# A change to a kernel

A Trainium2 kernel in raw Bass. Each change is traced through the code before it is run; then its result is given, and at the end why.

## The inputs

From the reference program:

~~~python
kernel_name = 'mk_cond_resid_d4_seqx_r8_958dd9'
~~~

The reference program's inputs, by name, type and shape:

~~~text
x: float32 [128, 32, 256]
itok_B_1_198: int32 [128]
itok_Bx257_0_4111: int32 [128, 257]
itok_B_37_3939: int32 [128]
itok_B_0_6: int32 [128]
itok_B_0_7: int32 [128]
fside_8xS_0: float32 [8, 32]
L0_cond_weights: float32 [200, 32, 32]
L1_cond_Wq: float32 [256, 256]
L1_cond_Wk: float32 [128, 256]
L1_cond_Wv: float32 [128, 256]
L1_cond_Wo: float32 [256, 256]
L1_cond_q_norm_scale: float32 [32]
L1_cond_k_norm_scale: float32 [32]
L1_cond_k_blocks: float32 [4112, 4, 16, 32]
L1_cond_v_blocks: float32 [4112, 4, 16, 32]
L2_cond_W: float32 [256, 256]
L2_cond_A: float32 [8, 16, 256]
L2_cond_Bm: float32 [8, 256, 16]
L2_cond_scalings: float32 [8]
L3_cond_weights: float32 [8, 32, 32]
~~~

## The kernel

This version passes the check below. Parts that the changes do not touch are left out, as marked.

~~~python
import numpy as np
import concourse.bass as bass
from concourse import mybir
from contextlib import ExitStack
F32 = mybir.dt.float32
I32 = mybir.dt.int32
ALU = mybir.AluOpType
ACT = mybir.ActivationFunctionType
AX = mybir.AxisListType
P = 128
B, T, D = 128, 32, 256
ROWS = B * T
BPT = P // T
TILES = ROWS // P
G, GSZ, HD = 4, 2, 32
H = G * GSZ
QK = (H + G) * HD
KV = G * HD
BLK = 16
NBLK = 257
CACHE = 4112
WINDOW = 128
SCALE = 256.0 ** -0.5
EPS = 1e-6
THETA = 10000.0
ROW_G = BLK * HD
ROW_B = G * ROW_G
WS = 3
NW = B * WS
RS = 11
RSP = 12
KEYS = RS * BLK
KC = KEYS // 2
PH = 4
PB = B // PH
PROWS = PB * T
UROWS = PROWS // 2
PAIRS_ALL = ROWS // (2 * P)
OFFS = WINDOW + BLK - 2
BIG = 1 << 20
NEG = -1.0e30
RANK = 16
NAD = P // RANK
TP = NBLK + 15
NP = PB // 2
STEPS = NP + 3
UNIT_AT = NP // 2 + 3
PIECES = {0: (("y", 0),), 1: (("y", 1),), 2: (("lo", 0),), 3: (("x3", 0),), 4: (("l3", 0), ("x3", 1)),
          5: (("l3", 1), ("x3", 2)), 6: (("l3", 2), ("x3", 3)), 7: (("l3", 3),)}
TWO_PI_HI = 6.28125
TWO_PI_LO = float(2 * np.pi - 6.28125)
MAGIC = 12582912.0
PI = float(np.float32(3.1415925))
INV_FREQ = (np.float32(1.0) / np.float32(THETA) ** (np.arange(HD // 2, dtype=np.float32) / np.float32(HD // 2))).astype(np.float32)
def build(nc, a):
    ctx = ExitStack()
    with ctx:
        def sb(name, shape, dt=F32):
            return ctx.enter_context(nc.sbuf_tensor(name, shape, dt))
        def sem(name):
            return ctx.enter_context(nc.semaphore(name))
        def dram(name, shape, dt=F32):
            return nc.dram_tensor(name, shape, dt, kind="Internal").ap()
# ... lines 64 to 66 left out
        v_by_block = a["L1_cond_v_blocks"].rearrange("n g o d -> n (g o d)")
# ... lines 68 to 76 left out
        merged_v = dram("merged_v", [NW, ROW_B])
        v_keys = dram("v_keys", [PH, PB, RSP * ROW_B])
        v_keys_by_key = v_keys.rearrange("h b (k e) -> h k b e", e=KV)
        v_keys_by_slot = v_keys.rearrange("h b (u q e) -> h u b q e", u=3, q=4)
        k_slots = dram("k_slots", [2, B * RSP], I32)
        ident = sb("ident", [P, P])
        wqkv = sb("wqkv", [P, 2, 512])
# ... lines 84 to 88 left out
        spare = sb("spare", [P, 1024])
        w3_bd = sb("w3_bd", [P, 8, P])
        b3_all = sb("b3_all", [P, TILES])
        tables = sb("tables", [P, 2, TILES, HD])
# ... lines 93 to 101 left out
        slot_now = sb("slot_now", [P, 2 * 3], I32)
        kv_col = sb("kv_col", [P, 8], I32)
        cols = sb("cols", [P, 16])
        row_idx = sb("row_idx", [P, TILES], I32)
        w_idx = sb("w_idx", [P, WS], I32)
        idx_cols = sb("idx_cols", [P, 4], I32)
        arena = sb("arena", [P, 26112])
        rows_all = arena[:, 0:12288].rearrange("p (j e) -> p j e", j=WS)
        rows_kv = arena[:, 0:12288].rearrange("p (j o n e) -> p j n o e", j=WS, o=BLK, n=2)
        blk_k = arena[:, 12288:18432].rearrange("p (j e) -> p j e", j=WS)
        blk_v = arena[:, 18432:24576].rearrange("p (j e) -> p j e", j=WS)
        k_raw = arena[:, 0:6144].rearrange("p (u g o d) -> p u g o d", u=3, g=G, o=BLK)
        v_raw = [arena[:, at:at + 6144].rearrange("p (u e) -> p u e", u=3) for at in (6144, 0)]
        v_perm = [arena[:, at:at + 6144].rearrange("p (u e) -> p u e", u=3) for at in (17920, 6144)]
        kT = arena[:, 12288:17920].rearrange("p (b k) -> p b k", b=PB)
        vK = arena[:, 17920:26112].rearrange("p (c n d) -> p c n d", c=2, d=HD)
        ring = sb("ring", [P, 8032])
        stage = ring[:, 4608:5632]
        wq_n = stage[:, 0:512].rearrange("p (c n) -> p c n", c=2)
        wk_n = stage[:, 512:768]
        wv_n = stage[:, 768:1024]
        late = arena[:, 20480:22528]
        wo_n = late[:, 0:512].rearrange("p (c n) -> p c n", c=2)
        w_n = late[:, 512:1024].rearrange("p (c n) -> p c n", c=2)
        a_n = late[:, 1024:1280]
        wo_p = late[:, 1536:2048].rearrange("p (c h n) -> p c h n", c=2, h=GSZ)
# ... lines 128 to 161 left out
        n_idx_bc = sb("n_idx_bc", [P, B], I32)
        def cut(at, n):
            return ring[:, at:at + n]
        PAIR = 2 * P
        PAIRS = TILES // 2
# ... lines 167 to 171 left out
        def x1_stores(t, rounds):
            return 16 * len(range(t, rounds, 3))
# ... lines 174 to 196 left out
        PR = 4
# ... lines 198 to 210 left out
        q_heads = qT_ph[:, :, :].rearrange("p a b -> p (a b)")
        oT_ph = small[:, 0:GSZ * PROWS].rearrange("p (h r) -> p h r", h=GSZ)
        low = small[:, GSZ * PROWS:GSZ * PROWS + 512]
        bank = [ctx.enter_context(nc.psum_tensor(f"bank{i}", [P, 512], F32)) for i in range(8)]
        names = """weights_in qkv_in const_in table_in kv_in idx_in w0_gath w3_gath w0_eye w3_eye w0_out w3_out w0_in w3_in b3_in
            w0_clear w3_clear row_const tab_const pool_const ident_ready pool_step wtr_done wtr_moved w_eye dve_pre
            angles_ready act_pre dve_tab keys_out keys_back xt_in0 xt_in1 xt_in2 xt_in3 l0_done x1_ready x1_out0 x1_out1 x1_out2
            kv_done sq_done ms_done sqrt_done v_copied dve_a rows_ready reader_step rows_out
            key_step idx_sent idx_turned idx_ready base_sorted base_out rows_in0 rows_in1 rows_in2 k_spread v_spread
            x1_in0 x1_in1 x1_in2 x1_in3 q_done qsq_done
            qms_done qsqrt_done dve_q q_ready qtr_done qt_ready qt_out0 qt_out1 qt_out2 qt_out3 blk_in0 blk_in2
            merged_k_out merged_v_out slots_out slots_back q_in0 q_in1 x1_unit0 x1_unit1
            k_orig_in k_merged_in v_orig_in v_merged_in v_sorted v_stored v_part0 v_part1 v_part2 v_part3 slots_now k_sorted0 k_sorted1 ktr_done ktr_moved0 ktr_moved1 mask_ready s_done shifted_done exp_done inv_done norm_done pt_done pt_moved av_done
            o_moved0 o_moved1 y_done y_moved lo_done lo_moved x3_done x3_moved l3_done l3_moved out_done0 out_done1
            end_y_done end_y_moved end_lo_done end_lo_moved end_x3_done end_x3_moved0 end_x3_moved1 end_l3_done end_l3_moved0 end_l3_moved1""".split()
        S = {n: sem(n) for n in names}
        END_Y = (bank[5], bank[0])
        END_LO = (bank[6], bank[1])
        END_X3 = (bank[7], bank[2], bank[3], bank[4])
        END_L3 = (bank[5], bank[0], bank[6], bank[1])
        def end_rows(k):
            return slice(UROWS + UROWS // 2 * k, UROWS + UROWS // 2 * (k + 1))
        def end_tile(q):
            return slice(UROWS + P * q, UROWS + P * q + P)
        block = ctx.enter_context(nc.Block())
        def rounds(do, last):
            for r in range(last):
                do(r, r % 4, lambda lo, hi=99: lo <= r < hi)
        def phases(do):
            for ph in range(PH):
                do(ph, ph > 0, ph < PH - 1)
        AV_BANK = (bank[4], bank[7])
        def own_heads(b, g):
            return (oT_ph[HD * g:HD * g + HD, :, (b - 3) * T:(b + 1) * T].rearrange("p h (b t) -> p b h t", b=4),
                    AV_BANK[b // 4 % 2][HD * g:HD * g + HD, :].rearrange("p (b g h t) -> p b g h t", b=4, g=2, h=GSZ)[:, :, g % 2])
# ... lines 246 to 260 left out
        NWT = len(wtr)
        NQKV = 8
        BASE = (0, 2)
        SPREAD_AT = 5
        W3_AT = 6
        WTR_AT = 4
        @block.sync
        def _(sp):
            for dst, src in ((table_i[:, :], a["itok_Bx257_0_4111"]),
                             (kv_col[:, 0:1], a["itok_B_37_3939"].rearrange("(b o) -> b o", o=1))):
                sp.dma_start(dst, src).then_inc(S["table_in"], 16)
            lens = a["itok_B_37_3939"].rearrange("(o b) -> o b", o=1)
            sp.dma_start(kv_bc_i[:, 0, :], lens.broadcast_to([P, B])).then_inc(S["kv_in"], 16)
            for dst, src in ((wq_n, a["L1_cond_Wq"].rearrange("(c p) d -> p c d", p=P)),
                             (wk_n, a["L1_cond_Wk"]), (wv_n, a["L1_cond_Wv"])):
                sp.dma_start(dst, src).then_inc(S["qkv_in"], 16)
            sp.wait_ge(S["dve_tab"], 1)
            sp.dma_start(writer_keys.rearrange("(j b) -> b j", j=WS), wkey, allow_slow_non_contiguous=True).then_inc(S["keys_out"], 16)
            sp.wait_ge(S["keys_out"], 16)
            sp.dma_start(wkey_bc, writer_keys.rearrange("(o w) -> o w", o=1).broadcast_to([P, NW])).then_inc(S["keys_back"], 16)
            def load_rounds(to, r, n):
                sp.dma_start(to, x1_T[:, r:r + n].rearrange("p i c r -> p (i c r)")).then_inc(S[X1_IN[r]], 16)
# ... lines 283 to 314 left out
            def a2(r, s4, on):
                if r in (4, 6):
                    sp.wait_ge(S["q_done"], r - 2)
                    load_rounds(x1q_two[r // 2 - 2], r + 8, 2)
                if r == 3:
                    sp.wait_ge(S["w3_out"], 32)
                    sp.dma_start(b3_all[:, :], b3_by_b.rearrange("(i j) d -> (j d) i", j=BPT), allow_slow_non_contiguous=True).then_inc(S["b3_in"], 16)
                if on(6, PAIRS + 6):
                    here = r - 6
                    sp.wait_ge(S["qt_ready"], r - 5)
                    sp.dma_start(q_T[:, GSZ * PAIR * here:GSZ * PAIR * (here + 1)], qt[here % 4]).then_inc(S[f"qt_out{here % 4}"], 16)
# ... lines 326 to 328 left out
            def load_w3(ph):
                for j in range(BPT):
                    sp.dma_start(w3_bd[T * j:T * j + T, :, T * j:T * j + T],
                                 w3_by_b.rearrange("(i j) (t d) -> j t i d", j=BPT, d=T)[j][:, bass.ds(ph * 8, 8), :]
                                 ).then_inc(S["w3_in"], 16)
            def store(ph, i):
                sp.wait_ge(S["l3_moved"], 8 * ph + i + 1)
                sp.dma_start(out_rows[bass.ds(ph * PROWS + i * P, P), :], o_t[i % 2]).then_inc(S[f"out_done{i % 2}"], 16)
            def load_q(ph, half):
                sp.dma_start(q_heads[:, GSZ * UROWS * half:GSZ * UROWS * (half + 1)],
                             q_T[:, bass.ds(ph * (GSZ * PROWS) + half * (GSZ * UROWS), GSZ * UROWS)]).then_inc(S[f"q_in{half}"], 16)
            def load_x1(ph, half):
                at = (ph * PROWS + half * UROWS) // PAIR
                for c in range(2):
                    sp.dma_start(xT_ph[:, c, half * UROWS:(half + 1) * UROWS].rearrange("p (i r) -> p i r", i=2),
                                 x1_T[:, at:at + 2, c, :]).then_inc(S[f"x1_unit{half}"], 16)
            def load_values(ph, part, c):
                sp.dma_start(vK[0:KC, c, 32 * part:32 * part + 32, :].rearrange("p (b g) d -> p b (g d)", g=G),
                             v_keys_by_key[ph, c * KC:c * KC + KC, 8 * part:8 * part + 8, :]).then_inc(S[f"v_part{part}"], 16)
            def phase(ph, later, more):
                if later:
                    sp.wait_ge(S["x3_done"], 8 * ph - 4)
                    load_x1(ph, 0)
                    sp.wait_ge(S["av_done"], ph * PB)
                    load_values(ph, 2, 0)
                    for i in range(4, 8):
                        store(ph - 1, i)
                        if i < 7:
                            load_values(ph, *((2, 1), (3, 0), (3, 1))[i - 4])
                    sp.wait_ge(S["x3_done"], 8 * ph)
                    load_x1(ph, 1)
                    sp.wait_ge(S["l3_done"], 8 * ph)
                else:
                    for c in range(2):
                        load_values(0, 2, c)
                    load_x1(ph, 0)
                    for c in range(2):
                        load_values(0, 3, c)
                    load_x1(ph, 1)
                    sp.wait_ge(S["w3_clear"], 1)
                load_w3(ph)
                if more:
                    sp.wait_ge(S["s_done"], ph * PB + 25)
                    load_q(ph + 1, 0)
                    sp.wait_ge(S["v_stored"], 16 * 3 * (ph + 2))
                    load_values(ph + 1, 0, 0)
                for i in range(3):
                    store(ph, i)
                    if more:
                        load_values(ph + 1, *((0, 1), (1, 0), (1, 1))[i])
                if more:
                    sp.wait_ge(S["s_done"], ph * PB + PB)
                    load_q(ph + 1, 1)
                store(ph, 3)
            load_q(0, 0)
            sp.wait_ge(S["v_stored"], 16 * 3)
            for c in range(2):
                load_values(0, 0, c)
# ... lines 387 to 397 left out
        def _(pool):
            g = nc.gpsimd
            steps = [0]
            def link(ins):
                ins.then_inc(S["pool_step"], 1)
                steps[0] += 1
                pool.wait_ge(S["pool_step"], steps[0])
            g.iota(iota_row, pattern=[[1, NBLK]], base=0, channel_multiplier=0,
                   allow_small_or_imprecise_dtypes=True).then_inc(S["tab_const"], 1)
            g.memset(small[:, NBLK:TP], 0.0).then_inc(S["tab_const"], 1)
            g.iota(kv_col[:, 1:2], pattern=[[0, 1]], base=0, channel_multiplier=1).then_inc(S["pool_const"], 1)
# ... lines 409 to 421 left out
            g.iota(order_bc, pattern=[[1, WS], [WS, B]], base=1, channel_multiplier=0,
                   allow_small_or_imprecise_dtypes=True).then_inc(S["row_const"], 1)
            g.iota(own_w, pattern=[[1, WS]], base=1, channel_multiplier=WS,
                   allow_small_or_imprecise_dtypes=True).then_inc(S["row_const"], 1)
            g.iota(t_io, pattern=[[1, T]], base=0, channel_multiplier=0,
                   allow_small_or_imprecise_dtypes=True).then_inc(S["row_const"], 1)
            pool.wait_ge(S["dve_tab"], 1)
            pool.wait_ge(S["w0_in"], 16 * 2 * BPT)
# ... lines 430 to 439 left out
            for i, j in enumerate(BASE):
                pool.wait_ge(S[f"blk_in{j}"], 32)
                for n, blk in enumerate((blk_k, blk_v)):
                    g.tensor_copy(rows_kv[:, j, n, :, :].rearrange("p o (g d) -> p o g d", g=G),
                                  blk[:, j, :].rearrange("p (g o d) -> p o g d", g=G, o=BLK)).then_inc(S["base_sorted"], 1)
                pool.wait_ge(S["base_sorted"], 2 * i + 2)
                for to in ((j,), (j, 1))[i]:
                    pool.dma_start(block_rows_by_b[to], rows_all[:, j, :]).then_inc(S["base_out"], 16)
            pool.wait_ge(S["weights_in"], 16 * 5)
            for oc in range(2):
# ... lines 450 to 486 left out
            for j in range(WS):
                pool.wait_ge(S[f"rows_in{j}"], 16)
                g.tensor_copy(blk_v[:, j, :].rearrange("p (g o d) -> p g o d", g=G, o=BLK),
                              rows_kv[:, j, 1, :, :].rearrange("p o (g d) -> p g o d", g=G)).then_inc(S["v_spread"], 1)
                pool.wait_ge(S["v_spread"], j + 1)
                pool.dma_start(merged_v.rearrange("(b j) e -> j b e", j=WS)[j], blk_v[:, j, :]).then_inc(S["merged_v_out"], 16)
            pool.wait_ge(S["slots_back"], 32)
            pool.wait_ge(S["k_spread"], WS)
            def gather_one(dst, src, n, u, done):
                g.indirect_dma_start(dst, None, src, bass.IndirectOffsetOnAxis(ap=slot_now[:, 3 * n + u:3 * n + u + 1], axis=0),
                                     bounds_check=(CACHE, NW)[n] - 1, oob_is_err=False).then_inc(S[done], 16)
            def gather_keys(n, u):
                gather_one(k_raw[:, u].rearrange("p g o d -> p (g o d)"), (k_by_block, merged_k)[n], n, u, ("k_orig_in", "k_merged_in")[n])
            def gather_values(first, n, u):
                gather_one(v_raw[0 if first else 1][:, u], (v_by_block, merged_v)[n], n, u, ("v_orig_in", "v_merged_in")[n])
            def sort_values(ph, u):
                where = 1 if ph else 0
                g.tensor_copy(v_perm[where][:, u].rearrange("p (o g d) -> p g o d", o=BLK, g=G),
                              v_raw[where][:, u].rearrange("p (g o d) -> p g o d", g=G, o=BLK)).then_inc(S["v_sorted"], 1)
                pool.wait_ge(S["v_sorted"], 3 * ph + u + 1)
                pool.dma_start(v_keys_by_slot[ph, u], v_perm[where][:, u]).then_inc(S["v_stored"], 16)
            g.tensor_copy(slot_now[:, :], slot_idx[:, 0, :]).then_inc(S["slots_now"], 1)
            pool.wait_ge(S["slots_now"], 1)
            for u in range(3):
                gather_keys(0, u)
            for u in range(3):
                gather_values(True, 0, u)
            pool.wait_ge(S["k_orig_in"], 16 * 3)
            pool.wait_ge(S["merged_k_out"], 16 * WS)
            for u in range(3):
                gather_keys(1, u)
            pool.wait_ge(S["v_orig_in"], 16 * 3)
            pool.wait_ge(S["merged_v_out"], 16 * WS)
            for u in range(3):
                gather_values(True, 1, u)
            pool.wait_ge(S["v_merged_in"], 16 * 3)
            for u in range(3):
                sort_values(0, u)
            pool.wait_ge(S["qtr_done"], PAIRS)
            def phase(ph, later, more):
                for b in range(PB + 1):
                    if b < PB:
                        if b >= 8:
                            pool.wait_ge(S["shifted_done"], 2 * (ph * PB + b - 7))
                        elif later:
                            pool.wait_ge(S["shifted_done"], 2 * (ph * PB))
                        at = pool.value_load(mask_at[0:1, bass.ds(ph * PB + b, 1)], min_val=0, max_val=OFFS)
                        g.tensor_tensor(masks[b % 8], mask_wide[:, bass.ds(at, KEYS)],
                                        cols[:, 15:16].broadcast_to([P, KEYS]), op=ALU.add).then_inc(S["mask_ready"], 1)
                    if more and b >= 1:
                        if b == 1:
                            for half in range(2):
                                pool.wait_ge(S[f"k_sorted{half}"], 3 * ph + 3)
                            pool.wait_ge(S["v_merged_in"], 16 * 3 * (ph + 1))
                            g.tensor_copy(slot_now[:, :], slot_idx[:, ph + 1, :]).then_inc(S["slots_now"], 1)
                            pool.wait_ge(S["slots_now"], ph + 2)
                        if 4 <= b < 7:
                            gather_values(False, 0, b - 4)
                        if b == 9:
                            pool.wait_ge(S["v_orig_in"], 16 * 3 * (ph + 2))
                        if 9 <= b < 12:
                            gather_values(False, 1, b - 9)
                        if b == 14:
                            pool.wait_ge(S["v_merged_in"], 16 * 3 * (ph + 2))
                            pool.wait_ge(S["v_stored"], 16 * 3 * (ph + 1))
                        if 14 <= b < 17:
                            sort_values(ph + 1, b - 14)
                        if 17 <= b < 20:
                            gather_keys(0, b - 17)
                        if b == 22:
                            pool.wait_ge(S["k_orig_in"], 16 * 3 * (ph + 2))
                        if 22 <= b < 25:
                            gather_keys(1, b - 22)
            phases(phase)
        @block.tensor
        def _(pe):
            mm = nc.tensor.matmul
            pe.wait_ge(S["qkv_in"], 16 * 3)
            pe.wait_ge(S["ident_ready"], 1)
            for n in range(NQKV):
                if n >= 4:
                    pe.wait_ge(S["wtr_moved"], n - 3)
                nc.tensor.transpose(bank[n % 4][:, 0:P], wtr[n][0], ident[:, :]).then_inc(S["wtr_done"], 1)
            pe.wait_ge(S["wtr_moved"], NQKV)
            pe.wait_ge(S["w0_in"], 16 * 2 * BPT)
# ... lines 572 to 606 left out
            def a2(r, s4, on):
                s = s4 % 2
                if on(0, PAIRS):
                    pe.wait_ge(S[X1_IN[r]], 32 if r >= 12 else 16)
                    if on(4):
                        pe.wait_ge(S["dve_q"], 5 * (r - 4) + 2)
# ... lines 613 to 666 left out
            def transpose_keys(ph, u, later):
                if u == 0 and later:
                    pe.wait_ge(S["shifted_done"], 2 * (ph * PB))
                for half in range(2):
                    pe.wait_ge(S[f"k_sorted{half}"], 3 * ph + u + 1)
                for n in range(4 * u, 4 * u + 4):
                    if n >= 2:
                        pe.wait_ge(S[f"ktr_moved{n % 2}"], 6 * ph + n // 2)
                    for o in range(4):
                        last = nc.tensor.transpose(bank[n % 2][:, o * P:o * P + P], k_perm[u % 2][(n % 4) // 2][:, 4 * (n % 2) + o, :], ident[:, :])
                    last.then_inc(S["ktr_done"], 1)
            def phase(ph, later, more):
                for half in range(2):
                    pe.wait_ge(S[f"ktr_moved{half}"], 6 * ph + 6)
                for step in range(STEPS):
                    if step < NP:
                        if step % 8 == 0:
                            pe.wait_ge(S[f"q_in{step // 8}"], 16 * (ph + 1))
                        if step or later:
                            pe.wait_ge(S["shifted_done"], 2 * (ph * PB + 2 * step))
                        for i in range(2):
                            b = 2 * step + i
                            for g in range(G):
                                last = mm(bank[g // 2][64 * (g % 2):64 * (g % 2) + 64, KEYS * i:KEYS * i + KEYS],
                                          q_heads[HD * g:HD * g + HD, 64 * b:64 * b + 64], kT[HD * g:HD * g + HD, b, :],
                                          start=True, stop=True)
                            last.then_inc(S["s_done"], 1)
                    if 0 <= step - 2 < NP:
                        for b in (2 * (step - 2), 2 * (step - 2) + 1):
                            pe.wait_ge(S["norm_done"], 2 * (ph * PB + b + 1))
                            if later or b >= 2:
                                pe.wait_ge(S["pt_moved"], ph * PB + b - 1)
                            for c in range(2):
                                for j in range(2):
                                    last = nc.tensor.transpose(bank[2 + b % 2][0:KC, (2 * c + j) * P:(2 * c + j + 1) * P],
                                                               normed[b % PR][:, j, c * KC:c * KC + KC], ident[:, :])
                            last.then_inc(S["pt_done"], 1)
                    if later and step in PIECES:
                        for piece in PIECES[step]:
                            finish((2 * ph - 1, 1, ph), piece, False)
                    if step - UNIT_AT in PIECES:
                        for piece in PIECES[step - UNIT_AT]:
                            finish((2 * ph, 0, ph + 1), piece, not later)
                    if 0 <= step - 3:
                        for b in (2 * (step - 3), 2 * (step - 3) + 1):
                            pe.wait_ge(S["pt_moved"], ph * PB + b + 1)
                            if b % 8 == 0:
                                pe.wait_ge(S[f"v_part{b // 8}"], 16 * 2 * (ph + 1))
                            if b % 4 == 0 and 8 * ph + b // 4 > 1:
                                for half in range(2):
                                    pe.wait_ge(S[f"o_moved{half}"], 8 * ph + b // 4 - 1)
                            for c in range(2):
                                for j in range(2):
                                    last = mm(AV_BANK[b // 4 % 2][64 * j:64 * j + 64, (b % 4) * P:(b % 4) * P + P],
                                              vK[0:KC, c, b * G + 2 * j:b * G + 2 * j + 2, :].rearrange("p g d -> p (g d)"),
                                              pT[b % 4][0:KC, c * 256 + j * P:c * 256 + j * P + P], start=c == 0, stop=c == 1)
                            last.then_inc(S["av_done"], 1)
                    if more and 0 <= step - NP < 3:
                        transpose_keys(ph + 1, step - NP, True)
            def end_y(k):
                for j in range(2):
                    pe.wait_ge(S[f"o_moved{j}"], (4 * PH - 1 + k) * 2)
                if k == 0:
                    pe.wait_ge(S["l3_moved"], 4 * (2 * PH - 1))
                else:
                    pe.wait_ge(S["shifted_done"], 2 * B)
                for q in range(2):
                    for h in range(GSZ):
                        last = mm(END_Y[k][:, 256 * q:256 * q + 256], woT[:, h, q * P:q * P + P], oT_ph[:, h, end_rows(k)],
                                  start=h == 0, stop=h == GSZ - 1)
                last.then_inc(S["end_y_done"], 1)
            def end_lo(k):
                pe.wait_ge(S["end_y_moved"], k + 1)
                if k == 0:
                    pe.wait_ge(S["x3_moved"], 4 * (2 * PH - 1))
                for c in range(2):
                    last = mm(END_LO[k][:, 0:256], aT[:, c, :], xT_ph[:, c, end_rows(k)], start=c == 0, stop=c == 1)
                last.then_inc(S["end_lo_done"], 1)
            def end_x3(q):
                if q == 1:
                    pe.wait_ge(S["pt_moved"], B)
                for c in range(2):
                    mm(END_X3[q][:, 0:D], xT_ph[:, c, end_tile(q)], wT[:, c, :], start=c == 0, stop=False)
                pe.wait_ge(S["end_lo_moved"], q // 2 + 1)
                mm(END_X3[q][:, 0:D], low[:, q * P:q * P + P], bT[:, :], start=False, stop=True).then_inc(S["end_x3_done"], 1)
            def end_l3(q):
                if q == 0:
                    pe.wait_ge(S["w3_in"], 16 * BPT * PH)
                pe.wait_ge(S[f"end_x3_moved{q % 2}"], q // 2 + 1)
                mm(END_L3[q][:, 0:D], w3_bd[:, 4 + q, :], end_x3_tiles[q], start=True, stop=True).then_inc(S["end_l3_done"], 1)
# ... lines 757 to 772 left out
        def _(dve):
            v = nc.vector
            steps = [0]
            def link(ins):
                ins.then_inc(S["dve_pre"], 1)
                steps[0] += 1
                dve.wait_ge(S["dve_pre"], steps[0])
# ... lines 780 to 859 left out
            def put_gain(n, out_t):
                gain_b = lambda o: gain[:, n, None, o:o + 16].broadcast_to([P, TILES, 16])
                for half in range(2):
                    o, m = 16 * half, 16 - 16 * half
                    for part, at in ((0, o), (1, m)):
                        link(v.tensor_tensor(out_t[:, part, :, o:o + 16], tables[:, part, :, o:o + 16], gain_b(at), op=ALU.mult))
# ... lines 866 to 868 left out
            def read_step(n):
                link(v.tensor_tensor_reduce(out=scrap[:, 0:NBLK], in0=table[:, n:n + NBLK], in1=hot_r, scale=1.0, scalar=0.0,
                                            op0=ALU.mult, op1=ALU.add, accum_out=read_blk[:, n:n + 1]))
            def match_step(n):
                link(v.scalar_tensor_tensor(scrap, wkey_bc, read_blk[:, n:n + 1], order_bc, ALU.is_equal, ALU.mult))
                link(v.tensor_reduce(read_w[:, n:n + 1], scrap, axis=AX.X, op=ALU.max))
            def by_head(t, heads):
                return t[:, 0:2 * heads * HD].rearrange("p (i h d) -> p i h d", i=2, d=HD)
            def scale_heads(ps, heads, rs, chain):
                v.tensor_tensor(by_head(nrm, heads), ps,
                                rs.rearrange("p (i h) -> p i h", i=2)[:, :, :, None].broadcast_to([P, 2, heads, HD]),
                                op=ALU.mult).then_inc(S[chain], 1)
            def rotate_heads(heads, table, at, chain):
                v.tensor_tensor(by_head(rot_c, heads), by_head(nrm, heads),
                                table[:, 0, at, :][:, :, None, :].broadcast_to([P, 2, heads, HD]), op=ALU.mult).then_inc(S[chain], 1)
                for half in range(2):
                    o, m = half * 16, 16 - half * 16
                    v.tensor_tensor(by_head(rot_s, heads)[:, :, :, o:o + 16], by_head(nrm, heads)[:, :, :, m:m + 16],
                                    table[:, 1, at, o:o + 16][:, :, None, :].broadcast_to([P, 2, heads, 16]), op=ALU.mult
                                    ).then_inc(S[chain], 1)
# ... lines 889 to 956 left out
            rounds(a2, PAIRS + 2)
            def finish(w, piece, first):
                unit, half, batch0, turn = w
                r0 = UROWS * half
                what, q = piece
                if what == "y":
                    dve.wait_ge(S[f"x1_unit{half}"], 32 * turn)
                    dve.wait_ge(S["y_done"], 2 * unit + q + 1)
                    v.tensor_tensor(xT_ph[:, q, r0:r0 + UROWS], bank[5 + q][:, :], xT_ph[:, q, r0:r0 + UROWS],
                                    op=ALU.add).then_inc(S["y_moved"], 1)
                elif what == "lo":
                    dve.wait_ge(S["lo_done"], unit + 1)
                    if not first:
                        dve.wait_ge(S["x3_done"], 4 * unit)
                    v.tensor_tensor(low[:, :].rearrange("p (b t) -> p b t", t=T),
                                    bank[5][:, :].rearrange("p (b t) -> p b t", t=T),
                                    adapt[:, bass.ds(batch0, 16)][:, :, None].broadcast_to([P, 16, T]),
                                    op=ALU.mult).then_inc(S["lo_moved"], 1)
            def sort_keys(ph, u, later):
                if u == 0:
                    dve.wait_ge(S["k_merged_in"], 16 * 3 * (ph + 1))
                if u < 2 and later:
                    dve.wait_ge(S["ktr_done"], 12 * ph)
                if u == 2:
                    dve.wait_ge(S["ktr_done"], 12 * ph + 4)
                v.tensor_copy(k_perm[u % 2][0].rearrange("p o (g d) -> p o g d", g=G),
                     k_raw[:, u, :, 0:8, :].rearrange("p g o d -> p o g d")).then_inc(S["k_sorted1"], 1)
            def move_keys(ph, u, later):
                if u == 0 and later:
                    dve.wait_ge(S["s_done"], ph * PB)
                q = 4 if u < 2 else 3
                for o4 in (1, 3):
                    n = 4 * u + o4
                    dve.wait_ge(S["ktr_done"], 12 * ph + n + 1)
                    v.tensor_copy(
                        kT[:, :, u * 64:u * 64 + 16 * q].rearrange("p b (r o) -> p b r o", o=BLK)[:, :, :, 4 * o4:4 * o4 + 4],
                        bank[n % 2][:, :].rearrange("p (o b r) -> p b r o", o=4, r=4)[:, :, 0:q, :]).then_inc(S["ktr_moved1"], 1)
            def phase(ph, later, more):
                for step in range(STEPS + 1):
                    if step < NP:
                        for i in range(2):
                            b = 2 * step + i
                            if i == 0:
                                dve.wait_ge(S["s_done"], ph * PB + b + 2)
                            dve.wait_ge(S["mask_ready"], ph * PB + b + 1)
                            if i == 0 and b >= 4:
                                dve.wait_ge(S["exp_done"], 2 * (ph * PB + b - 2))
                            elif i == 0 and later:
                                dve.wait_ge(S["exp_done"], 2 * (ph * PB))
                            for j in range(2):
                                v.tensor_tensor_reduce(out=shifted[b % 4][:, j, :], in0=bank[j][:, KEYS * i:KEYS * i + KEYS],
                                                       in1=masks[b % 8], scale=-1.0, scalar=3.0e38, op0=ALU.add, op1=ALU.min,
                                                       accum_out=neg_max[:, 2 * b + j:2 * b + j + 1]).then_inc(S["shifted_done"], 1)
                    b = 2 * (step - 4) + 1
                    if b >= 0 and b % 4 == 3:
                        dve.wait_ge(S["av_done"], ph * PB + b + 1)
                        if later:
                            dve.wait_ge(S["y_done"], 4 * ph - 2 + 2 * (b // 16))
                        for g in range(2):
                            last = v.tensor_copy(*own_heads(b, g))
                        last.then_inc(S["o_moved0"], 1)
                    if 0 <= step - 1 < NP:
                        for b in (2 * (step - 1), 2 * (step - 1) + 1):
                            dve.wait_ge(S["exp_done"], 2 * (ph * PB + b + 1))
                            v.reciprocal(p_inv[:, 2 * b:2 * b + 2], p_sum[:, 2 * b:2 * b + 2]).then_inc(S["inv_done"], 1)
                            dve.wait_ge(S["inv_done"], ph * PB + b + 1)
                            if b >= PR:
                                dve.wait_ge(S["pt_done"], ph * PB + b - PR + 1)
                            elif later:
                                dve.wait_ge(S["pt_done"], ph * PB)
                            for j in range(2):
                                v.tensor_scalar(normed[b % PR][:, j, :], probs[b % PR][:, j, :], p_inv[:, 2 * b + j:2 * b + j + 1], 1.0,
                                                ALU.mult, ALU.mult).then_inc(S["norm_done"], 1)
                    if later and step in PIECES:
                        for piece in PIECES[step]:
                            finish((2 * ph - 1, 1, ph * PB - 16, ph), piece, False)
                    if step - UNIT_AT in PIECES:
                        for piece in PIECES[step - UNIT_AT]:
                            finish((2 * ph, 0, ph * PB, ph + 1), piece, not later)
                    if more and 0 <= step - NP + 1 < 3:
                        sort_keys(ph + 1, step - NP + 1, True)
                    if more and 0 <= step - NP < 3:
                        move_keys(ph + 1, step - NP, True)
# ... lines 1040 to 1045 left out
            def end_y(k):
                if k == 0:
                    dve.wait_ge(S["x1_unit1"], 32 * PH)
                dve.wait_ge(S["end_y_done"], k + 1)
                v.tensor_tensor(xT_ph[:, :, end_rows(k)], END_Y[k][:, :].rearrange("p (q r) -> p q r", q=2),
                                xT_ph[:, :, end_rows(k)], op=ALU.add).then_inc(S["end_y_moved"], 1)
            def end_lo(k):
                if k == 0:
                    dve.wait_ge(S["x3_done"], 4 * (2 * PH - 1))
                dve.wait_ge(S["end_lo_done"], k + 1)
                v.tensor_tensor(low[:, 256 * k:256 * k + 256].rearrange("p (b t) -> p b t", t=T),
                                END_LO[k][:, 0:256].rearrange("p (b t) -> p b t", t=T),
                                adapt[:, B - 16 + 8 * k:B - 8 + 8 * k][:, :, None].broadcast_to([P, 8, T]),
                                op=ALU.mult).then_inc(S["end_lo_moved"], 1)
# ... lines 1060 to 1073 left out
        def _(act):
# ... lines 1075 to 1098 left out
            def move_weight(n):
                _, dst, by_head = wtr[n]
                act.wait_ge(S["wtr_done"], n + 1)
                src = bank[n % 4][:, 0:P] if n < NQKV else bank[6 + n % 2][:, 0:P]
                if by_head:
                    s_.activation(dst, src.rearrange("p (g h d) -> p g h d", g=2, h=2), ACT.Copy).then_inc(S["wtr_moved"], 1)
                else:
                    s_.activation(dst, src, ACT.Copy).then_inc(S["wtr_moved"], 1)
            for n in range(NQKV):
                move_weight(n)
            def send_w3():
                act.wait_ge(S["w3_gath"], 32)
                s_.activation(w3_rows[:, 0::T + 1], w3_rows[:, 0::T + 1], ACT.Identity, bias=1.0).then_inc(S["w3_eye"], 1)
                act.wait_ge(S["w3_eye"], 1)
                act.dma_start(w3_by_b, w3_rows).then_inc(S["w3_out"], 16)
                act.dma_start(b3_by_b, b3_rows).then_inc(S["w3_out"], 16)
# ... lines 1115 to 1144 left out
            def spread_keys(j):
                act.wait_ge(S[f"rows_in{j}"], 16)
                s_.activation(blk_k[:, j, :].rearrange("p (g o d) -> p g o d", g=G, o=BLK),
                              rows_kv[:, j, 0, :, :].rearrange("p o (g d) -> p g o d", g=G), ACT.Copy).then_inc(S["k_spread"], 1)
                act.wait_ge(S["k_spread"], j + 1)
                act.dma_start(merged_k.rearrange("(b j) e -> j b e", j=WS)[j], blk_k[:, j, :]).then_inc(S["merged_k_out"], 16)
# ... lines 1151 to 1176 left out
            act.wait_ge(S["b3_in"], 16)
            def finish(w, piece, first):
                unit, q0 = w
                what, q = piece
# ... lines 1181 to 1184 left out
                    s_.activation(x3[q % 2], bank[6][:, 0:D], ACT.Copy).then_inc(S["x3_moved"], 1)
                elif what == "l3":
                    act.wait_ge(S["l3_done"], 4 * unit + q + 1)
                    if q > 1 or not first:
                        act.wait_ge(S[f"out_done{q % 2}"], 32 * unit + 16 * (q // 2))
                    s_.activation(o_t[q % 2], bank[5][:, 0:D], ACT.Identity, bias=b3_all[:, bass.ds(q0 + q, 1)]
                                  ).then_inc(S["l3_moved"], 1)
            def sort_keys(ph, u, later):
                if u == 0:
                    act.wait_ge(S["k_merged_in"], 16 * 3 * (ph + 1))
                if u < 2 and later:
                    act.wait_ge(S["ktr_done"], 12 * ph)
                if u == 2:
                    act.wait_ge(S["ktr_done"], 12 * ph + 4)
                s_.activation(k_perm[u % 2][1].rearrange("p o (g d) -> p o g d", g=G),
                     k_raw[:, u, :, 8:16, :].rearrange("p g o d -> p o g d"), ACT.Copy).then_inc(S["k_sorted0"], 1)
            def move_keys(ph, u, later):
                if u == 0 and later:
                    act.wait_ge(S["s_done"], ph * PB)
                q = 4 if u < 2 else 3
                for o4 in (0, 2):
                    n = 4 * u + o4
                    act.wait_ge(S["ktr_done"], 12 * ph + n + 1)
                    s_.activation(
                        kT[:, :, u * 64:u * 64 + 16 * q].rearrange("p b (r o) -> p b r o", o=BLK)[:, :, :, 4 * o4:4 * o4 + 4],
                        bank[n % 2][:, :].rearrange("p (o b r) -> p b r o", o=4, r=4)[:, :, 0:q, :], ACT.Copy).then_inc(S["ktr_moved0"], 1)
            def phase(ph, later, more):
                for step in range(STEPS + 1):
                    for i in range(2):
                        b = 2 * step + i
                        if b < PB:
                            if b >= PR:
                                act.wait_ge(S["norm_done"], 2 * (ph * PB + b - PR + 1))
                            for j in range(2):
                                act.wait_ge(S["shifted_done"], 2 * (ph * PB + b) + j + 1)
                                s_.activation(probs[b % PR][:, j, :], shifted[b % 4][:, j, :], ACT.Exp, scale=-1.0,
                                              bias=neg_max[:, 2 * b + j:2 * b + j + 1],
                                              accum_out=p_sum[:, 2 * b + j:2 * b + j + 1]).then_inc(S["exp_done"], 1)
                        b = 2 * (step - 2) + i
                        if 0 <= b < PB:
                            act.wait_ge(S["pt_done"], ph * PB + b + 1)
                            if b >= 4:
                                act.wait_ge(S["av_done"], ph * PB + b - 3)
                            elif later:
                                act.wait_ge(S["av_done"], ph * PB)
                            s_.activation(pT[b % 4][0:KC, :], bank[2 + b % 2][0:KC, :], ACT.Copy).then_inc(S["pt_moved"], 1)
                        b = 2 * (step - 4) + 1
                        if i == 0 and b >= 0 and b % 4 == 3:
                            act.wait_ge(S["av_done"], ph * PB + b + 1)
                            if later:
                                act.wait_ge(S["y_done"], 4 * ph - 2 + 2 * (b // 16))
                            for g in range(2, 4):
                                last = s_.activation(*own_heads(b, g), ACT.Copy)
                            last.then_inc(S["o_moved1"], 1)
                    if later and step in PIECES:
                        for piece in PIECES[step]:
                            finish((2 * ph - 1, 8 * ph - 4), piece, False)
                    if step - UNIT_AT in PIECES:
                        for piece in PIECES[step - UNIT_AT]:
                            finish((2 * ph, 8 * ph), piece, not later)
                    if more and 0 <= step - NP + 1 < 3:
                        sort_keys(ph + 1, step - NP + 1, True)
                    if more and 0 <= step - NP < 3:
                        move_keys(ph + 1, step - NP, True)
# ... lines 1249 to 1265 left out
_INS = ["x", "itok_B_1_198", "itok_Bx257_0_4111", "itok_B_37_3939", "itok_B_0_6", "itok_B_0_7", "fside_8xS_0",
# ... lines 1267 to 1269 left out
def kernel(**inputs):
# ... lines 1271 to 1276 left out
    for name in _INS:
        arr = _np.ascontiguousarray(inputs[name])
        arrays[f"in_{name}"] = arr
        aps[name] = nc.dram_tensor(f"in_{name}", arr.shape, _mybir.dt.from_np(arr.dtype), kind="ExternalInput").ap()
    aps["out"] = nc.dram_tensor("out", (B, T, D), _mybir.dt.float32, kind="ExternalOutput").ap()
# ... lines 1282 to 1285 left out
~~~

## The check

Each version is built for the chip and then run in the instruction-level simulator with its race detector on. The run must end, and the outputs must be finite and agree with the reference within bounds. A version can fail by a data race, a semaphore race, a deadlock, NaN or inf, wrong values, a read of memory that it has not written, or a refusal by the build. The simulator fills memory that was never written with NaN and refuses most reads of bytes that still belong to an earlier tile.

## Change 1, to the kernel above

~~~diff
--- before.py
+++ after.py
@@ -111,8 +111,10 @@
         blk_k = arena[:, 12288:18432].rearrange("p (j e) -> p j e", j=WS)
         blk_v = arena[:, 18432:24576].rearrange("p (j e) -> p j e", j=WS)
         k_raw = arena[:, 0:6144].rearrange("p (u g o d) -> p u g o d", u=3, g=G, o=BLK)
-        v_raw = [arena[:, at:at + 6144].rearrange("p (u e) -> p u e", u=3) for at in (6144, 0)]
-        v_perm = [arena[:, at:at + 6144].rearrange("p (u e) -> p u e", u=3) for at in (17920, 6144)]
+        v_raw = arena[:, 6144:12288].rearrange("p (u e) -> p u e", u=3)
+        v_perm0 = arena[:, 17920:24064].rearrange("p (u e) -> p u e", u=3)
+        v_perm_even = tables[:, :, :, :].rearrange("p a i d -> p (a i d)")
+        v_perm_odd = [spare[:, :], wqkv[:, :, :].rearrange("p a b -> p (a b)")]
         kT = arena[:, 12288:17920].rearrange("p (b k) -> p b k", b=PB)
         vK = arena[:, 17920:26112].rearrange("p (c n d) -> p c n d", c=2, d=HD)
         ring = sb("ring", [P, 8032])
@@ -370,7 +372,7 @@
                 if more:
                     sp.wait_ge(S["s_done"], ph * PB + 25)
                     load_q(ph + 1, 0)
-                    sp.wait_ge(S["v_stored"], 16 * 3 * (ph + 2))
+                    sp.wait_ge(S["v_stored"], 48 + 64 * (ph + 1))
                     load_values(ph + 1, 0, 0)
                 for i in range(3):
                     store(ph, i)
@@ -497,20 +499,27 @@
                                      bounds_check=(CACHE, NW)[n] - 1, oob_is_err=False).then_inc(S[done], 16)
             def gather_keys(n, u):
                 gather_one(k_raw[:, u].rearrange("p g o d -> p (g o d)"), (k_by_block, merged_k)[n], n, u, ("k_orig_in", "k_merged_in")[n])
-            def gather_values(first, n, u):
-                gather_one(v_raw[0 if first else 1][:, u], (v_by_block, merged_v)[n], n, u, ("v_orig_in", "v_merged_in")[n])
+            def gather_values(n, u):
+                gather_one(v_raw[:, u], (v_by_block, merged_v)[n], n, u, ("v_orig_in", "v_merged_in")[n])
+            def turn_values(dst, src, lo, hi, count, to):
+                g.tensor_copy(dst.rearrange("p (o g d) -> p g o d", o=hi - lo, g=G),
+                              src.rearrange("p (g o d) -> p g o d", g=G, o=BLK)[:, :, lo:hi, :]).then_inc(S["v_sorted"], 1)
+                pool.wait_ge(S["v_sorted"], count)
+                pool.dma_start(to[:, :, KV * lo:KV * hi], dst).then_inc(S["v_stored"], 16)
             def sort_values(ph, u):
-                where = 1 if ph else 0
-                g.tensor_copy(v_perm[where][:, u].rearrange("p (o g d) -> p g o d", o=BLK, g=G),
-                              v_raw[where][:, u].rearrange("p (g o d) -> p g o d", g=G, o=BLK)).then_inc(S["v_sorted"], 1)
-                pool.wait_ge(S["v_sorted"], 3 * ph + u + 1)
-                pool.dma_start(v_keys_by_slot[ph, u], v_perm[where][:, u]).then_inc(S["v_stored"], 16)
+                done = 4 * ph - 1
+                to = v_keys_by_slot[ph, u]
+                if u == 1:
+                    for half in range(2):
+                        turn_values(v_perm_odd[half], v_raw[:, u], 8 * half, 8 * half + 8, done + 2 + half, to)
+                else:
+                    turn_values(v_perm_even, v_raw[:, u], 0, BLK, done + 1 + 3 * (u // 2), to)
             g.tensor_copy(slot_now[:, :], slot_idx[:, 0, :]).then_inc(S["slots_now"], 1)
             pool.wait_ge(S["slots_now"], 1)
             for u in range(3):
                 gather_keys(0, u)
             for u in range(3):
-                gather_values(True, 0, u)
+                gather_values(0, u)
             pool.wait_ge(S["k_orig_in"], 16 * 3)
             pool.wait_ge(S["merged_k_out"], 16 * WS)
             for u in range(3):
@@ -518,10 +527,10 @@
             pool.wait_ge(S["v_orig_in"], 16 * 3)
             pool.wait_ge(S["merged_v_out"], 16 * WS)
             for u in range(3):
-                gather_values(True, 1, u)
+                gather_values(1, u)
             pool.wait_ge(S["v_merged_in"], 16 * 3)
             for u in range(3):
-                sort_values(0, u)
+                turn_values(v_perm0[:, u], v_raw[:, u], 0, BLK, u + 1, v_keys_by_slot[0, u])
             pool.wait_ge(S["qtr_done"], PAIRS)
             def phase(ph, later, more):
                 for b in range(PB + 1):
@@ -540,23 +549,22 @@
                             pool.wait_ge(S["v_merged_in"], 16 * 3 * (ph + 1))
                             g.tensor_copy(slot_now[:, :], slot_idx[:, ph + 1, :]).then_inc(S["slots_now"], 1)
                             pool.wait_ge(S["slots_now"], ph + 2)
-                        if 4 <= b < 7:
-                            gather_values(False, 0, b - 4)
-                        if b == 9:
+                        if b == 11:
                             pool.wait_ge(S["v_orig_in"], 16 * 3 * (ph + 2))
-                        if 9 <= b < 12:
-                            gather_values(False, 1, b - 9)
                         if b == 14:
+                            pool.wait_ge(S["k_orig_in"], 16 * 3 * (ph + 2))
+                        for n, v0, k0 in ((0, 4, 7), (1, 11, 14)):
+                            if 0 <= b - v0 < 3:
+                                gather_values(n, b - v0)
+                            if 0 <= b - k0 < 3:
+                                gather_keys(n, b - k0)
+                        if b == 19:
                             pool.wait_ge(S["v_merged_in"], 16 * 3 * (ph + 2))
-                            pool.wait_ge(S["v_stored"], 16 * 3 * (ph + 1))
-                        if 14 <= b < 17:
-                            sort_values(ph + 1, b - 14)
-                        if 17 <= b < 20:
-                            gather_keys(0, b - 17)
-                        if b == 22:
-                            pool.wait_ge(S["k_orig_in"], 16 * 3 * (ph + 2))
-                        if 22 <= b < 25:
-                            gather_keys(1, b - 22)
+                            pool.wait_ge(S["ktr_done"], 12 * (ph + 1))
+                        if b == 24:
+                            pool.wait_ge(S["v_stored"], 48 + 64 * ph + 16)
+                        if b in (19, 21, 24):
+                            sort_values(ph + 1, (19, 21, 24).index(b))
             phases(phase)
         @block.tensor
         def _(pe):
@@ -977,6 +985,7 @@
                     dve.wait_ge(S["k_merged_in"], 16 * 3 * (ph + 1))
                 if u < 2 and later:
                     dve.wait_ge(S["ktr_done"], 12 * ph)
+                    dve.wait_ge(S["v_stored"], 48 + 64 * ph)
                 if u == 2:
                     dve.wait_ge(S["ktr_done"], 12 * ph + 4)
                 v.tensor_copy(k_perm[u % 2][0].rearrange("p o (g d) -> p o g d", g=G),
@@ -1194,6 +1203,7 @@
                     act.wait_ge(S["k_merged_in"], 16 * 3 * (ph + 1))
                 if u < 2 and later:
                     act.wait_ge(S["ktr_done"], 12 * ph)
+                    act.wait_ge(S["v_stored"], 48 + 64 * ph)
                 if u == 2:
                     act.wait_ge(S["ktr_done"], 12 * ph + 4)
                 s_.activation(k_perm[u % 2][1].rearrange("p o (g d) -> p o g d", g=G),
~~~

### Trace

1. The diff, hunk by hunk.
 - Arena views: `v_raw` becomes one view at 6144:12288. `v_perm0` is 17920:24064. `v_perm_even` lies over `tables`, and `v_perm_odd` over `spare` and `wqkv`.
 - Sync queue: the `v_stored` target before `load_values(ph + 1, 0, 0)` becomes `48 + 64 * (ph + 1)`.
 - Pool helpers: `gather_values` loses `first`. `turn_values` is new. `sort_values` splits u=1 into two halves, with new `v_sorted` counts.
 - Pool prologue: it uses `turn_values` with `v_perm0`.
 - Pool phase: gathers are at b=4..6 (v), 7..9 (k), 11..13 (v merged) and 14..16 (k merged). Sorts are at b=19, 21, 24. A `ktr_done` wait is new, and the old `v_stored` wait at b=14 becomes a partial one at b=24.
 - Vector and Scalar `sort_keys`: a new wait on `v_stored` at `48 + 64 * ph` for u<2.

2. Shapes. TILES = 4096/128 = 32, so `tables` holds 2*32*32 = 2048 floats per partition. One slot is BLK*KV = 16*128 = 2048, so it fits. `spare` holds 1024 and `wqkv` 2*512 = 1024. Each half is 8*128 = 1024, so both fit. `v_keys_by_slot[ph, u]` has a last dim of 12*2048/12 = 2048, and `to[:, :, KV * lo:KV * hi]` cuts 0:1024 and 1024:2048. The source slice `[:, :, lo:hi, :]` takes keys lo..hi of each head, into a destination of `o=hi - lo` keys. All operands are SBUF, which Pool may use. No new space is allocated.

3. `v_sorted` counts. The prologue gives 1, 2, 3. Target phase 1 has done=3: u=0 waits 4, u=1 waits 5 and 6, u=2 waits 3+1+3 = 7. Target 2 has done=7, giving 8, 9, 10, 11. Target 3 gives 12 to 15. Each copy is waited for before its DMA is issued, so every count is exact.

4. `v_stored` totals. The prologue issues three stores, 48. Each later phase issues 1+2+1 = 4 stores, 64. After target phase p the total is 48+64p. The sync wait for ph=0 is 112 and the `sort_keys(1)` wait is 112; for the last target, 3, both are 240. These are full totals.

5. Gathers. Is `v_raw` free at b=4 of phase 0? Its readers are the three prologue copies, and the waits on `v_sorted` 1..3 close them. In later phases the readers are closed by the `v_sorted` waits of steps 19, 21, 24. Is `k_raw` free at b=7? At b=1 Pool waits `k_sorted0/1 >= 3 * ph + 3`, after all three key sorts of this phase. The merged gathers follow full waits: `v_orig_in` 96 at b=11 and `k_orig_in` 96 at b=14, for ph=0. `slot_now` is rewritten at b=1 only after `v_merged_in` is full and `k_sorted` shows `k_merged_in` full. The order of the gathers holds.

6. Does the removal of the old b=14 wait leave prologue stores in flight at b=19? At b=19 Pool has waited `shifted_done >= 2 * 12`, so b=0..11 are shifted. PE's scores for b=10, 11 are issued at step 5, after PE passed `v_part0` at step 3, where b=0 enters the values matmul. Those loads were issued by sync after `v_stored >= 48`. The prologue total is therefore complete by b=19 of phase 0. In later phases, the key sorts wait for the previous full total before `k_sorted` lets Pool past b=1. The base value at b=19 is exactly 48+64ph.

7. The temporary buffers. The `k_perm` definition is left out; the added waits suggest that it shares `spare` and `wqkv`. Readers of `k_perm` are PE transposes, 12 counts per phase, and Pool waits `ktr_done >= 12 * (ph + 1)` at b=19, the full count through the current phase. The reverse direction is held by the full `v_stored` wait in `sort_keys` on both engines; u=2 follows u=0 on each queue. The last readers of `tables` are partly in lines left out, so they are not judged.

8. The wait at b=24: `pool.wait_ge(S["v_stored"], 48 + 64 * ph + 16)`. For ph=0 the target is 64. What is in flight? At b=19, `sort_values(1, 0)` copies into `v_perm_even` and issues store A, +16. At b=21, `sort_values(1, 1)` issues store B0 from `spare`, +16, and store B1 from `wqkv`, +16. All three increment `v_stored`. Between A's issue and B0's issue, does Pool wait for A? The code has the shifted waits, the mask work, and `pool.wait_ge(S["v_sorted"], 5)`. None of them touches A's completion.

9. Can something else order A before B0? Sync waits for the full 112, and Vector and Scalar wait for 112. Nobody waits for 64 except this line. So at b=24 the value can rise from 48 to as much as 96 by any mix of A, B0 and B1. The value 64 can be met by B0 alone, or by a share of each of the three.

10. Does one issuing queue repair this? The Trainium skill's page on DMA says that two DMAs through the same engine are not ordered by their queue, and that nothing orders DMAs across the 16 engines. It also warns about two DMAs in flight sharing one semaphore: the later DMA's early increments fill the count of the earlier. Values 48 to 64 are exactly that case.

11. Consequence. `sort_values(1, 2)` then runs `turn_values(v_perm_even, v_raw[:, 2], 0, 16, 7, to)`, whose copy writes `tables` while store A may still read it. The intended guard is a wait that different increments can meet. The same memory pair is then also unordered. It repeats for ph=1 (target 128) and ph=2 (target 192).

12. Contrast with the other waits that reuse a buffer. `out_done0` and `out_done1` are split by slot, `qt_out0..3` likewise, and `rows_in0..2` too. The removed version waited for all 48 of a phase before it issued more. No printed wait of that kind takes a partial total with later DMAs on the same semaphore in flight.

13. Deadlock. Pool at b=19 needs `ktr_done` 12, finished before step 0 of PE's phase. At b=24 it needs `shifted_done` 34, from step 8. Sync blocks on 112 until Pool's b=24, with no dependence of Pool on sync's later work. `sort_keys` at step 15 waits for 112, long since issued. No cycle shows.

14. Weighing. Shapes, counts and gather order hold, and the full-total waits hold. The partial wait at b=24 of phase 0 is met first and is reached on every schedule. Its ambiguity exists whatever the timing, since three stores share `v_stored` and are unordered. The overwrite of `v_perm_even` is the data race that follows from it. The forecast is a semaphore race on `v_stored`, with the data race on `tables` as the second candidate.

Verdict before the run: it fails with a semaphore race (chance of passing: 12 in 100).

### Result

The version failed with a semaphore race.

~~~text
SemaphoreRace: Pool (I-1096) waits for semaphore $191 v_stored >= 64, which can be met by Pool (I-1013) (incremented it to 64) and also by Pool (I-1049) (incremented it to 96): on hardware the wait may pass after either.
~~~

## Trying a fix

Steps 8 to 10 found this: for `ph` = 0 the target 64 counts one store above 48, while three are in flight. Pool I-1013, bringing 64, is likely the `v_perm_even` store; I-1049, bringing 96, the second half. Waiting for all three, 96, leaves no substitute.

~~~diff
--- before.py
+++ after.py
@@ -563,5 +563,5 @@
                             pool.wait_ge(S["ktr_done"], 12 * (ph + 1))
                         if b == 24:
-                            pool.wait_ge(S["v_stored"], 48 + 64 * ph + 16)
+                            pool.wait_ge(S["v_stored"], 48 + 64 * ph + 48)
                         if b in (19, 21, 24):
                             sort_values(ph + 1, (19, 21, 24).index(b))
~~~

At b=24 exactly three stores of the new target have been issued, so 96, 160 and 224 are full totals and the `v_perm_even` store has landed before its buffer is rewritten. The fourth store follows the wait, so no deadlock arises and the later totals 112, 176 and 240 stand. The main risk is a hidden race with left-out readers of `tables`, `spare` or `wqkv`; the printed orderings otherwise hold. Chance of passing: 84 in 100.

The patched version passed the check.

The pass confirms that a wait for all three stores closes the reported race; the patched version was not run on a chip. It cures the fault but adds more order than needed: the u=2 copy rewrites only `v_perm_even`, yet now waits for both `v_perm_odd` stores too. That gives up their overlap with this copy. A semaphore of its own for the first store, with the other totals on `v_stored` lowered to match, would keep it. Which store each instruction number names stays likely.

## Why change 1 failed

The deciding rule comes from the message and from the DMA page of the Trainium skill: one queue does not order the completions of its DMAs across the DMA engines, and two in flight on one semaphore can fill each other's count.

Before the change, each u had its own part of `v_perm`, and the wait at b=14 took the full total of the earlier stores before the next sorts.

A run on a chip could go wrong (not run): the wait may pass early, and the u=2 copy could overwrite `v_perm_even` while the first store still reads it, sending wrong values to `v_keys`.

The trace in hindsight. Steps 8 to 10 decided it, and the numbers in the message agree with step 9. The overwrite of step 11 follows from the early pass; the patched version does not have it, because its wait at b=24 is met only when every store issued so far has landed. Step 7 took the place of `k_perm` from the added waits and left the readers of `tables` unjudged, since those lines are left out. The failing result settles neither; the patched version, which keeps the same buffers, shows only that the check finds no fault there.

To carry over. When a change makes a wait on a shared DMA semaphore stop at a partial total, list every DMA on that semaphore that the total does not count. Each must be ordered after the wait, or after the increments that the wait counts; otherwise the count does not say which one has finished.
